# A change to a kernel

A Trainium2 kernel in raw Bass. Each change is traced through the code before it is run; then its result is given, and at the end why.

## The kernel

This version passes the check below. Parts that the changes do not touch are left out, as marked.

~~~python
from contextlib import ExitStack
import concourse.bass as bass
from concourse import mybir
F32 = mybir.dt.float32
F32R = mybir.dt.float32r
BF16 = mybir.dt.bfloat16
ALU = mybir.AluOpType
ACT = mybir.ActivationFunctionType
AX = mybir.AxisListType
P = 128
EPS_MIX = 1e-6
EPS_LN = 1e-5
NEG = -1e30
def mixer_moe_block(nc, x, W_up, conv_w, conv_b, Wq, Wk, Wv, W_ig, b_ig, W_fg, b_fg, norm_w, skip,
                    W_down, gate_w, ws_in, vs_in, ws_out, e_win, e_vin, e_wout, out):
    B, S, E = x.shape
    INNER = W_up.shape[1] // 2
# ... lines 18 to 23 left out
    NX, _, HX = e_win.shape
    NJ = NX * HX // P
    TOPK = 4
    G = 512
    NC = G // P
    HALVES = S // G
    NG = B * HALVES
    CS = S // P
    R = B * NH
    QD = Wq.shape[1]
    EARLY = B // 2
    LATE = HALVES * (B - EARLY)
    assert E == P and INNER == 2 * P and DH == 64 and NH == 4 and HX == 64 and HALVES == 2
    x_g = x.rearrange("b (f k p) e -> (b f) p k e", f=HALVES, p=P)
    out_g = out.rearrange("b (f k p) e -> (b f) p k e", f=HALVES, p=P)
# ... lines 39 to 44 stand in the diff
        def sb(name, shape, dt=F32):
            return ctx.enter_context(nc.sbuf_tensor(name, shape, dt))
        def sem(name):
            return ctx.enter_context(nc.semaphore(name))
        def sems(name, *counts):
            if not counts:
                return sem(name)
            return [sems(f"{name}_{i}", *counts[1:]) for i in range(counts[0])]
        bank = [ctx.enter_context(nc.psum_tensor(f"bank{i}", [P, 512], F32)) for i in range(8)]
        ident = sb("ident", [P, P])
        block_mask = sb("block_mask", [P, P])
        center = sb("center", [P, P])
        pair_rows = sb("pair_rows", [P, NJ, P], F32R)
# ... lines 58 to 63 left out
        gate_rows = sb("gate_rows", [NX, P])
        w_gate = sb("w_gate", [P, NX])
        w_down = sb("w_down", [P, NP, E])
        in_hi = sb("in_hi", [P, 2, NJ + 1, P], F32R)
        in_lo = sb("in_lo", [P, 2, NJ + 1, P], F32R)
        ewout = sb("ewout", [P, NJ, E])
# ... lines 70 to 97 left out
        xa = sb("xa", [P, NP, G])
        silu_z = sb("silu_z", [P, NP, G])
        xT2 = sb("xT2", [P, G])
        keyT = sb("keyT", [P, NP, G])
        vals = sb("vals", [P, NC, NH, DV])
        max_b = sb("max_b", [P, NH, G])
        D = sb("D", [P, 2, 2, 2, NP, P])
        C = sb("C", [P, 2, 2, NP, P])
        inter_w = sb("inter_w", [P, NP, G])
        keys = sb("keys", [P, 2, INNER])
        qs = sb("qs", [P, NP, G])
# ... lines 109 to 140 left out
        mixed = sb("mixed", [P, NP, G])
        y1 = sb("y1", [P, NC, E])
        st1 = sb("st1", [P, NC, 6])
        mv1 = sb("mv1", [P, NC, 2])
        ve1 = sb("ve1", [P, NC])
        rs1 = sb("rs1", [P, NC])
# ... lines 147 to 152 stand in the diff
        w_up = sb1("w_up", [P, 2 * INNER])
        qkv_block = sb1("qkv_block", [P, 3, NP, P])
        rows = sb1("rows", [8, INNER])
        v_center = sb1("v_center", [P, NP, P])
# ... lines 157 to 159 left out
        x_hi = sb1("x_hi", [P, HALVES, G], F32R)
        x_lo = sb1("x_lo", [P, HALVES, G], F32R)
        x_in = sb1("x_in", [P, HALVES, NC, E])
        x_t = sb1("x_t", [P, HALVES, G])
        xm = sb1("xm", [P, HALVES, NP, HALO + G])
        acc = sb1("acc", [P, HALVES, NP, G])
        xact = sb1("xact", [P, HALVES, 2 * NP, G])
        in_w = sb1("in_w", [P, 2, NJ + 1, P])
        pair_f = sb1("pair_f", [P, NJ, P])
        p1.close()
        yT = sb("yT", [P, G])
        yT_hi = sb("yT_hi", [P, G], F32R)
        yT_lo = sb("yT_lo", [P, G], F32R)
        ge = sb("ge", [P, NC, NX])
        ge1 = sb("ge1", [P, NC, NX])
        top = sb("top", [P, NC, 8])
        rest = sb("rest", [P, NC, NX + TOPK])
# ... lines 177 to 184 stand in the diff
        z2 = sb("z2", [P, NC, E])
        st2 = sb("st2", [P, NC, 6])
        mv2 = sb("mv2", [P, NC, 2])
        ve2 = sb("ve2", [P, NC])
        rs2 = sb("rs2", [P, NC])
        out_sb = sb("out_sb", [P, NC, E])
        x_loaded = sems("x_loaded", HALVES)
        xt_mm = sems("xt_mm", HALVES)
        xt_out = sems("xt_out", HALVES)
        x_lo_done = sems("x_lo_done", HALVES)
        up_mm = sems("up_mm", HALVES)
        up_out = sems("up_out", HALVES)
        halo_done = sem("halo_done")
        late_tap_done = sems("late_tap_done", HALVES)
        tap_done = sems("tap_done", HALVES)
        xact_done = sems("xact_done", HALVES)
        xact_stored = sems("xact_stored", HALVES)
        xt_stored = sems("xt_stored", HALVES)
        gate_x_mm = sems("gate_x_mm", HALVES)
        gate_mm = sems("gate_mm", HALVES)
# ... lines 205 to 223 left out
        key_mm, key_out = sems("key_mm", NP), sems("key_out", NP)
        val_mm, val_out = sems("val_mm", 2), sems("val_out", 2)
        qs_done = sem("qs_done")
        skip_done = sem("skip_done")
        score_mm, C_done = sems("score_mm", 2, 2), sems("C_done", 2, 2)
        keytok_mm, keytok_out = sems("keytok_mm", 2), sems("keytok_out", 2)
        u_mm, u_out = sems("u_mm", NC), sems("u_out", NC)
        upd_mm, kept_done, state_done = sems("upd_mm", NC), sems("kept_done", NC), sems("state_done", NC)
        sq_done, ssq_done = sem("sq_done"), sem("ssq_done")
        nrm_done = sems("nrm_done", 4)
        rh_done = sem("rh_done")
        hn_done = sem("hn_done")
        hnT_mm, mixed_done, hs_done = sems("hnT_mm", NP), sems("mixed_done", NP), sems("hs_done", NP)
# ... lines 237 to 241 left out
        yT_hi_done, yT_lo_done = sem("yT_hi_done"), sem("yT_lo_done")
        logit_mm, ge_done = sem("logit_mm"), sem("ge_done")
        route = sem("route")
        combT_mm, combT_out = sem("combT_mm"), sem("combT_out")
# ... lines 246 to 251 stand in the diff
        out_done = sem("out_done")
        def nth(g, per, i):
            return g * per + i + 1
        def alone(eng):
            eng.sem_inc(waited, 1)
        def groups(eng, mix, ffn, ready):
            for g in range(SCAN_GROUPS):
                mix(g, g - 1 if g else None, g % HALVES)
            ready()
            with eng.Fori(SCAN_GROUPS, NG - 2, HALVES) as g:
                mix(g, g - 1, 1)
                mix(g + 1, g, 0)
            mix(NG - 1, NG - 2, 1)
            ffn(NG - 1)
# ... lines 266 to 270 left out
        def taps_by(b, n):
            if isinstance(b, int) and b >= EARLY:
# ... lines 273 to 278 left out
        def prev(eng, s, g, per=1):
            if isinstance(g, int) and g == 0:
                return
            eng.wait_ge(s, g * per)
# ... lines 283 to 285 left out
        def _(sp):
# ... lines 287 to 292 left out
            load(rows[0:TAPS, :], conv_w, vec_in)
            for i, v in ((VB, conv_b), (VN, norm_w), (VS, skip), (VS + 1, skip)):
                load(rows[i:i + 1, :], v.rearrange("(a n) -> a n", a=1), vec_in)
# ... lines 296 to 302 left out
            load(b_i[:], b_ig.rearrange("(h a) -> h a", a=1).partition_broadcast(NC * B), mixer_w_in)
            load(b_f[:], b_fg.rearrange("(h a) -> h a", a=1).partition_broadcast(NC * B), mixer_w_in)
            load(w_down[:], W_down.rearrange("(s p) e -> p s e", p=P), mixer_w_in)
            assert n[0] == MIXER_DMAS, n[0]
            ffn_loads = [(ewout[:], e_wout.rearrange("(j t) h d -> (t h) j d", t=P // HX)), (wsout[:], ws_out)]
            for m, (w, w_shared) in enumerate(((e_win, ws_in), (e_vin, vs_in))):
                ffn_loads += [(in_w[:, m, 1:].rearrange("p j (t h) -> p (j t) h", h=HX), w.rearrange("e d h -> d e h")),
# ... lines 310 to 314 left out
            def phase1(b):
                first, last = isinstance(b, int) and b == 0, isinstance(b, int) and b == B - 1
                for f in range(HALVES):
                    if not last:
                        sp.wait_ge(xt_mm[f], b + 1)
                        sp.dma_start(x_in[:, f], x_g[HALVES * b + HALVES + f]).then_inc(x_loaded[f], 16)
                    if isinstance(b, int) and HALVES * b + f < FFN_DMAS:
# ... lines 322 to 349 left out
            def load_max(g):
                sp.dma_start(max_b[:], max_d[g].rearrange("h t -> (h t)").partition_broadcast(P)).then_inc(max_in, 16)
            def load_inter(g):
                for par in range(2):
                    sp.dma_start(inter_w[par * DH:(par + 1) * DH],
                                 inter_d[g].rearrange("(p two) t -> two p t", two=2)[par].partition_broadcast(DH)
                                 ).then_inc(inter_in, 16)
            def load_xa(g):
                sp.dma_start(xa[:], xact_d[g].rearrange("p (s t) -> p s t", t=G)[:, 0:NP]).then_inc(xa_in, 16)
            def load_z(g):
                sp.dma_start(silu_z[:], xact_d[g].rearrange("p (s t) -> p s t", t=G)[:, NP:]).then_inc(z_in, 16)
            def store_rows(dram, rows, s, f, part):
                by_chunk = dram.rearrange("(b f) h (k t) -> f k b h t", f=HALVES, k=NC)
                n = R // 2
                for k in range(NC):
                    r = k * R + part * n
                    sp.dma_start(by_chunk[f, k, batches(part)], rows[r:r + n, f]).then_inc(s, 16)
# ... lines 367 to 371 left out
            def load_decay(part):
                sp.wait_ge(decay_stored, 16 * (part + 1))
                c = slice(part * EARLY * CS, (part + 1) * EARLY * CS)
                for par in range(2):
                    for p in range(NP):
                        sp.dma_start(decay[par * DH:(par + 1) * DH, p, c],
                                     decay_d[2 * p + par, batches(part)].rearrange("b c -> (b c)").partition_broadcast(DH)
# ... lines 379 to 404 left out
            def mix(g, f, part):
                first = isinstance(g, int) and g == 0
                if isinstance(g, int) and g == 1:
# ... lines 408 to 410 left out
                sp.wait_ge(arg_sub, nth(g, 4, 3))
                if not (isinstance(g, int) and g == NG - 1):
# ... lines 413 to 421 left out
                    elif isinstance(g, int) and g == 2:
                        store_decay(1)
                        store_maxima(1, 0)
                        store_maxima(1, 1)
                        load_decay(1)
# ... lines 427 to 432 stand in the diff
                    for p in range(NP):
                        sp.wait_ge(hs_done[p], g + 1)
# ... lines 435 to 440 stand in the diff
                    sp.wait_ge(y1_done, g + 1)
# ... lines 442 to 454 stand in the diff
            pool.memset(ident[:], 0.0).then_inc(pool_const, 1)
            pool.memset(block_mask[:], 1.0).then_inc(pool_const, 1)
            pool.memset(center[:], -1.0 / DH).then_inc(pool_const, 1)
            pool.memset(pair_f[:], 0.0).then_inc(pool_const, 1)
# ... lines 459 to 461 left out
            pool.affine_select(out=ident[:], in_=ident[:], compare_op=ALU.not_equal, fill=1.0, base=0,
# ... lines 463 to 473 left out
            pool.tensor_tensor(center[:], center[:], ident[:], ALU.add).then_inc(pool_const, 1)
# ... lines 475 to 477 left out
            for m in range(3):
                for s in range(NP):
                    i = pool.tensor_tensor(qkv_block[:, m, s].rearrange("p (b d) -> p b d", d=QD), mask,
                                           qkv_small[:, m, s].unsqueeze(1).to_broadcast([P, P // QD, QD]), ALU.mult)
            i.then_inc(blocks_made, 1)
            halves = pair_f[:].rearrange("r j (t m) -> r j t m", t=P // HX)
            for part in range(2):
                pool.affine_select(out=halves, in_=halves, compare_op=ALU.not_equal, fill=1.0, base=-NX * part,
                                   pattern=[[-2, NJ], [-1, 2], [0, HX]], channel_multiplier=1).then_inc(pool_const, 1)
# ... lines 487 to 491 left out
            for m in range(2):
                pool.wait_ge(in_split, 1 + m)
                pool.tensor_tensor(in_lo[:, m], in_w[:, m], in_hi[:, m].bitcast(F32), ALU.subtract).then_inc(in_split, 1)
            pool.memset(vals[:, :, :, DH:DV], 1.0).then_inc(phase2_const, 1)
            masked = pool.to_reg(NEG)
            def args(g, kp):
# ... lines 498 to 500 left out
                for par in range(2):
                    prev(pool, C_done[kp][par], g)
                    pool.tensor_tensor(
                        D[:, kp, par],
                        a_g.rearrange("p k (s two) -> p two k s", two=2)[:, par, 2 * kp:2 * kp + 2]
                        .unsqueeze(3).to_broadcast([P, 2, NP, P]),
                        max_b[:].rearrange("p (s two) (k t) -> p two k s t", two=2, k=NC)[:, par, 2 * kp:2 * kp + 2],
                        ALU.subtract).then_inc(arg_sub, 1)
                for par in range(2):
                    pool.wait_ge(arg_sub, nth(g, 4, 2 * kp + par))
                    alone(pool)
# ... lines 512 to 516 left out
            def weigh_queries(g):
                pool.wait_ge(xa_in, 16 * (g + 1))
                pool.wait_ge(inter_in, 32 * (g + 1))
                prev(pool, u_mm[NC - 1], g)
                pool.tensor_tensor(qs[:], xa[:], inter_w[:], ALU.mult).then_inc(qs_done, 1)
            def mix(g, f, part):
                dec = decay[:].rearrange("p s (g k) -> p g k s", k=NC)[:, bass.ds(g, 1)].rearrange("p g k s -> p (g k) s")
                for k in range(NC):
                    if k:
                        pool.wait_ge(state_done[k - 1], g + 1)
                    else:
                        prev(pool, state_done[NC - 1], g)
                    if (part, k) in ((0, 0), (1, NC - 1)):
                        pool.sem_inc(kept_done[k], 1)
                    else:
                        pool.tensor_tensor(kept[:], state[:], dec[:, k, :].unsqueeze(2).to_broadcast([P, NP, 2 * DV]),
                                           ALU.mult).then_inc(kept_done[k], 1)
                    if k == 0:
                        prev(pool, down_mm, g)
                        alone(pool)
                    if k < NP:
                        pool.tensor_scalar(mixed[:, k], xa[:, k], vecs[:, k, VS:VS + 1], None, ALU.mult
                                           ).then_inc(skip_done, 1)
                    if k in (2, 3) and not (isinstance(g, int) and g == NG - 1):
                        args(g + 1, k - 2)
                for kp in range(2):
                    c = slice(2 * kp, 2 * kp + 2)
                    pool.wait_ge(nrm_done[3], nth(g, 2, kp))
                    pool.tensor_tensor(r_h[:, c].rearrange("p k h -> p (k h)"), var_h[:, c].rearrange("p k h -> p (k h)"),
                                       half[:, 0:2 * NH], ALU.pow).then_inc(rh_done, 1)
                    pool.wait_ge(rh_done, nth(g, 2, kp))
                    pool.tensor_tensor(hn[:, c].rearrange("p k (h d) -> p (k h) d", d=DH),
                                       u_sb[:, c].rearrange("p k h d -> p (k h) d")[:, :, 0:DH],
                                       r_h[:, c].rearrange("p k h -> p (k h)").unsqueeze(2).to_broadcast([P, 2 * NH, DH]),
                                       ALU.mult).then_inc(hn_done, 1)
                if not (isinstance(g, int) and g == NG - 1):
# ... lines 553 to 555 left out
                if f is not None:
# ... lines 557 to 565 left out
            pool.memset(gext[:, :, NX:NX + TOPK], -1.0).then_inc(phase2_const, 1)
            pool.memset(half[:], -0.5).then_inc(phase2_const, 1)
            pool.memset(combT[:].bitcast(F32), 0.0).then_inc(phase2_const, 1)
            pool.wait_ge(decay_in, 16 * 2 * NP)
            pool.wait_ge(phase2_const, 5)
            def ready():
# ... lines 572 to 575 left out
        def _(act):
            def copy(dst, src):
                return act.activation(dst, src, ACT.Copy)
# ... lines 579 to 586 left out
            def phase1_xt(b, f, n=0):
# ... lines 588 to 593 left out
                copy(x_t[:, f], bank[n][:]).then_inc(xt_out[f], 1)
            def phase1(b):
                first = isinstance(b, int) and b == 0
                for f in range(HALVES):
# ... lines 598 to 601 left out
                    for p in range(NP):
                        act.wait_ge(up_mm[f], b * 2 * NP + p + 1)
                        copy(xm[:, f, p, HALO:], bank[1 + p][:]).then_inc(up_out[f], 1)
# ... lines 605 to 618 left out
                    if f == 0:
                        act.wait_ge(up_out[0], b * 2 * NP + NP)
                        copy(xm[:, 1, :, 0:HALO], xm[:, 0, :, G:G + HALO]).then_inc(halo_done, 1)
# ... lines 622 to 626 left out
            def fold_parts():
                act.wait_ge(fold1_mm, 1)
                act.activation(w_key[:].rearrange("p s d -> p (s d)"), bank[5][:, 0:INNER], ACT.Copy, scale=DH ** -0.5)
                copy(v_center[:].rearrange("p s d -> p (s d)"), bank[5][:, INNER:])
                copy(w_up_t[:].rearrange("p s d -> p (s d)"), bank[6][:, 0:INNER])
                n8, small = 2 * NH * NP, bank[6][:, INNER:]
                copy(g_pad[:, 0:NP, :, R - NH:R], small[:, 0:n8].rearrange("p (s t h) -> p s t h", s=NP, t=2))
                copy(g_v[:].rearrange("p s d -> p (s d)"), small[:, n8:2 * n8])
                copy(w_gate[:], small[:, 2 * n8:2 * n8 + NX]).then_inc(fold1_out, 1)
            def fold_products():
                act.wait_ge(fold2_mm, 1)
                copy(w_val[:], bank[7][:, 0:INNER])
                copy(g_pad[:, NP, :, R - NH:R],
                     bank[7][:, INNER:INNER + 2 * NH].rearrange("p (t h) -> p t h", t=2)).then_inc(weights_ready, 1)
            def mix_front(g):
                for p in range(NP):
                    act.wait_ge(key_mm[p], g + 1)
                    prev(act, keytok_mm[1], g)
                    copy(keyT[:, p], bank[1 + p][:]).then_inc(key_out[p], 1)
                act.wait_ge(val_mm[0], g + 1)
                copy(vals[:, 0:2, :, 0:DH].rearrange("p k h d -> p (k h) d"),
                     bank[3][:].rearrange("p (q d) -> p q d", d=DH)).then_inc(val_out[0], 1)
            def decays(g):
                for q in range(4):
                    act.wait_ge(arg_masked, nth(g, 4, q))
# ... lines 652 to 680 left out
            def mix(g, f, part):
                first, second = (isinstance(g, int) and g == i for i in range(2))
                if isinstance(f, int) and f == 0:
# ... lines 684 to 686 left out
                if f is not None:
                    ffn_head(f)
                for j in range(NJ + 1):
                    if f is not None:
# ... lines 691 to 693 left out
                    if j in U_SLOT:
# ... lines 695 to 698 left out
                        if k == 0:
                            prev(act, hn_done, g, 2)
                        copy(u_sb[:, k].rearrange("p h d -> p (h d)"), bank[3][:, 0:NH * DV]).then_inc(u_out[k], 1)
                        if k % 2:
                            c = slice(k - 1, k + 1)
                            act.wait_ge(u_out[k], g + 1)
                            if k == 1:
                                prev(act, ssq_done, g, 2)
                            else:
                                act.wait_ge(ssq_done, nth(g, 2, 0))
# ... lines 709 to 711 left out
                last = isinstance(g, int) and g == NG - 1
# ... lines 713 to 716 left out
                if not last:
                    decays(g + 1)
                if not last:
                    mix_front(g + 1)
            def ffn_head(f):
                act.wait_ge(yT_mm, f + 1)
                prev2(act, z2_done, f)
                copy(yT[:], bank[7][:]).then_inc(yT_out, 1)
                copy(yT_hi[:], bank[7][:]).then_inc(yT_hi_done, 1)
                if isinstance(f, int) and f == 0:
                    scan_logs(1)
                act.wait_ge(logit_mm, f + 1)
                act.activation(ge[:].rearrange("p k e -> p (k e)"), bank[6][:, 0:NC * NX], ACT.Exp,
                               scale=-1.0).then_inc(ge_done, 1)
# ... lines 731 to 738 stand in the diff
                act.activation(s_in[:, j % 2], bank[4][:], ACT.Silu).then_inc(silu_done, 1)
            def ffn(f):
                ffn_head(f)
                for j in range(NJ + 1):
                    ffn_slot(f, j)
            def late_xm(h):
                b, f = late_half(h)
                act.wait_ge(tap_done[f], taps_by(b, 0))
                for p in range(NP):
                    act.wait_ge(up_mm[f], b * 2 * NP + p + 1)
                    copy(xm[:, f, p, HALO:], bank[LATE_UP[p]][:]).then_inc(up_out[f], 1)
# ... lines 750 to 752 left out
                for p in range(NP):
                    act.wait_ge(up_out[f], b * 2 * NP + p + 1)
                    act.activation(acc[:, f, p], xm[:, f, p, 0:G], ACT.Identity, bias=vecs[:, p, VB:VB + 1],
# ... lines 756 to 758 left out
            def late_xact(h):
                b, f = late_half(h)
                phase1_xact(*late_half(h - 1))
                if f == 0 and h < LATE:
                    act.wait_ge(up_out[0], b * 2 * NP + NP)
                    copy(xm[:, 1, :, 0:HALO], xm[:, 0, :, G:G + HALO]).then_inc(halo_done, 1)
# ... lines 765 to 782 left out
            def scan_ends(s):
                act.wait_ge(ends_mm, s + 1)
                copy(end_rows[:].rearrange("r k t f -> r (k t f)"), ends_bank(s)[0:R, 0:NC * 2 * HALVES]).then_inc(act_scan, 1)
# ... lines 786 to 816 left out
            for h in (2, 3):
                copy(max_b[:, h], bank[(1, 2, 3, 0)[h]][:]).then_inc(max_in, 4)
# ... lines 819 to 821 left out
            copy(inter_w[:, 0], bank[3][:]).then_inc(inter_in, 16)
# ... lines 823 to 827 left out
            groups(act, mix, ffn, lambda: None)
        @block.vector
        def _(dve):
# ... lines 831 to 833 left out
            dve.tensor_tensor(up_lo[:], w_up[:], up_hi[:].bitcast(F32), ALU.subtract).then_inc(up_split, 1)
# ... lines 835 to 837 left out
            def x_low(b, f):
                dve.wait_ge(xt_out[f], b + 1)
                dve.tensor_tensor(x_lo[:, f], x_t[:, f], x_hi[:, f].bitcast(F32), ALU.subtract
# ... lines 841 to 891 left out
            def scan_chunks(s):
# ... lines 893 to 899 left out
                dve.tensor_tensor(flat_rows(rows_a), flat_rows(pre_i), flat_rows(lfc), ALU.subtract).then_inc(dve_scan, 1)
# ... lines 901 to 907 left out
            def scan_carry(s):
# ... lines 909 to 923 left out
                dve.tensor_tensor(rows_decay[:], carry_rows[:, 0:CS], end_max[:], ALU.subtract).then_inc(dve_scan, 1)
            def scan_maxima(s):
# ... lines 926 to 936 left out
                dve.tensor_scalar(neg_end[:], last_max, -1.0, None, ALU.mult).then_inc(dve_scan, 1)
                dve.tensor_tensor(flat_rows(rows_floor), flat_rows(lfc), flat_rows(run_max), ALU.add).then_inc(dve_scan, 1)
            def back(s, n):
                dve.wait_ge(back_mm, 2 * BACK if s else n + 1)
                d = (a_tok, w_tok, floor_tok)[n][:].rearrange("p b f k h -> p f k b h")
                rows = back_bank(s, n)[:, 0:CS * R].rearrange("p (f k b h) -> p f k b h", f=HALVES, k=NC, b=B)
# ... lines 943 to 972 left out
            def weigh_scores(g, kp):
                for par in range(2):
                    dve.wait_ge(D_done, nth(g, 4, 2 * kp + par))
# ... lines 976 to 981 left out
            def weigh_keys(g, kp, part):
                dve.wait_ge(keytok_mm[kp], g + 1)
                n = 1 if kp and part else 2
                dve.tensor_tensor(keys[:, 0:n].rearrange("p k (h d) -> p (k h) d", d=DH),
                                  bank[0][:, 0:n * INNER].rearrange("p (q d) -> p q d", d=DH),
                                  of_group(w_tok, g)[:, 2 * kp:2 * kp + n, :].rearrange("p k h -> p (k h)")
                                  .unsqueeze(2).to_broadcast([P, n * NH, DH]), ALU.mult).then_inc(keytok_out[kp], 1)
# ... lines 989 to 1004 left out
            def head_scale(g, kp):
# ... lines 1006 to 1008 left out
                dve.scalar_tensor_tensor(nrm[:, c], total, -1.0, total, ALU.mult, ALU.max).then_inc(nrm_done[0], 1)
# ... lines 1010 to 1013 left out
                dve.scalar_tensor_tensor(nrm2[:, c], nrm1[:, c], EPS_MIX, nrm1[:, c], ALU.mult, ALU.mult
# ... lines 1015 to 1020 left out
                dve.scalar_tensor_tensor(var_h[:, c], ssq[:, c], 1.0 / DH, nrm2[:, c], ALU.mult, ALU.add
                                         ).then_inc(nrm_done[3], 1)
            def gate_heads(g):
                dve.wait_ge(skip_done, nth(g, NP, NP - 1))
                dve.wait_ge(z_in, 16 * (g + 1))
                for p in range(NP):
                    dve.wait_ge(hnT_mm[p], g + 1)
                    dve.scalar_tensor_tensor(mixed[:, p], bank[1 + p][:], vecs[:, p, VN:VN + 1], mixed[:, p],
                                             ALU.mult, ALU.add).then_inc(mixed_done[p], 1)
                for p in range(NP):
                    dve.wait_ge(mixed_done[p], g + 1)
                    dve.tensor_tensor(mixed[:, p], mixed[:, p], silu_z[:, p], ALU.mult
                                      ).then_inc(hs_done[p], 1)
            flat = lambda t: t[:].rearrange("p k e -> p (k e)")
            def statistics(g, src, st, mv, ve, st_s, mv_s, ve_s):
# ... lines 1036 to 1039 left out
                alone(dve)
# ... lines 1041 to 1045 left out
            def normalise(dst, src, mv, rs, s):
                for k in range(NC):
                    i = dve.tensor_scalar(dst[:, k], src[:, k], mv[:, k, 0:1], rs[:, k:k + 1], ALU.subtract, ALU.mult)
# ... lines 1049 to 1071 left out
            def mix(g, f, part):
                first = isinstance(g, int) and g == 0
# ... lines 1074 to 1076 left out
                if f is not None:
                    routing(f, 0)
                for j in range(NJ + 2):
                    if f is not None:
                        ffn_slot(f, j)
                    if isinstance(g, int):
                        scan_steps(g, j)
                    for what, arg in DVE_SLOT.get(j, ()):
                        if first:
                            late(LATE_STEPS.get((what, arg), 0))
                        if what == "route":
                            if f is not None:
                                routing(f, arg)
                        else:
                            {"C": weigh_scores, "K": lambda g, kp: weigh_keys(g, kp, part),
                             "S": lambda g, k: update_state(g, k, part), "R": head_scale}[what](g, arg) \
                                if arg is not None else gate_heads(g)
# ... lines 1094 to 1099 left out
                if f is not None:
                    ffn_sum(f)
                mixer_norm(g)
                if not (isinstance(g, int) and g == NG - 1):
                    mix_front(g + 1)
                yT_low(g)
                if f is not None:
                    ffn_norm(f)
# ... lines 1108 to 1113 stand in the diff
                if part == 0:
                    dve.wait_ge(ge_done, f + 1)
                    dve.tensor_scalar(ge1[:], ge[:], 1.0, None, ALU.add).then_inc(route, 1)
                    after(1)
                    dve.reciprocal(gext[:, :, 0:NX], ge1[:]).then_inc(route, 1)
                elif part == 1:
                    after(2)
                    alone(dve)
                    for k in range(NC):
                        i = dve.max(top[:, k], gext[:, k])
                    i.then_inc(route, 1)
                    after(3)
                    dve.memset(top[:, :, TOPK:8], -1.0).then_inc(route, 1)
                    after(4)
                    alone(dve)
                    for k in range(NC):
                        i = dve.match_replace(rest[:, k], top[:, k], gext[:, k], 0.0)
                    i.then_inc(route, 1)
                elif part == 2:
                    after(5)
                    dve.tensor_tensor(chosen[:], gext[:, :, 0:NX], rest[:, :, 0:NX], ALU.subtract).then_inc(route, 1)
                    after(6)
                    dve.tensor_reduce(csum[:], chosen[:], AX.X, ALU.add).then_inc(route, 1)
# ... lines 1137 to 1149 stand in the diff
                    dve.wait_ge(silu_done, nth(f, NJ + 1, j))
                    dve.wait_ge(vin_mm, nth(f, NJ + 1, j))
                    if j >= 3:
                        dve.wait_ge(h2_done, nth(f, NJ, j - 3))
                    dst = h2 if j == 0 else h1
# ... lines 1155 to 1162 stand in the diff
                dve.wait_ge(z2_done, f + 2)
                statistics(f, z2, st2, mv2, ve2, st2_done, mv2_done, ve2_done)
            def ffn_norm(f):
                dve.wait_ge(rs2_done, f + 1)
                prev(dve, out_stored, f, 16)
                normalise(out_sb, z2, mv2, rs2, out_done)
            def ffn(f):
                routing(f, 0)
                for j in range(NJ + 2):
# ... lines 1172 to 1181 left out
            groups(dve, mix, ffn, lambda: None)
        @block.tensor
        def _(pe):
            pe.wait_ge(pool_const, IDENT)
            def fold_parts():
# ... lines 1187 to 1189 left out
                for s in range(NP):
# ... lines 1191 to 1194 left out
                    pe.transpose(bank[6][:, c], w_up[:, c], ident[:])
# ... lines 1196 to 1199 left out
                pe.transpose(small[:, 2 * n8:2 * n8 + NX], gate_rows[:], ident[0:NX, 0:NX]).then_inc(fold1_mm, 1)
# ... lines 1201 to 1224 left out
            def phase1_xt(b, f, n=0):
# ... lines 1226 to 1228 left out
                elif not (isinstance(b, int) and b == 0):
                    pe.wait_ge(xt_out[1], b)
                for k in range(NC):
                    i = pe.transpose(bank[n][:, k * P:(k + 1) * P], x_in[:, f, k], ident[:])
                i.then_inc(xt_mm[f], 1)
            def phase1_up(b, f, q):
                if f:
                    pe.wait_ge(up_out[0], b * 2 * NP + q + 1)
                elif not (isinstance(b, int) and b == 0):
# ... lines 1238 to 1348 left out
            def key_tokens(g, kp, part):
                pe.wait_ge(state_done[1] if kp else val_out[1], g + 1)
                for k in range(1 if kp and part else 2):
                    for p in range(NP):
                        i = pe.transpose(bank[0][:, k * INNER + p * P:k * INNER + (p + 1) * P],
                                         keyT[:, p, (2 * kp + k) * P:(2 * kp + k + 1) * P], ident[:])
                i.then_inc(keytok_mm[kp], 1)
            def chunk(g, k, part):
                kp, kk = k // 2, k % 2
                pe.wait_ge(u_out[k - 1] if k else val_out[0], g + 1)
                if k == 0:
                    if isinstance(g, int) and g == 0:
# ... lines 1361 to 1363 left out
                    prev(pe, state_done[NC - 1], g)
# ... lines 1365 to 1386 left out
            def head_transposes(g):
                pe.wait_ge(hn_done, nth(g, 2, 1))
                if isinstance(g, int) and g == 2:
                    pe.wait_ge(back_out, 2 * BACK)
                for p in range(NP):
                    pe.wait_ge(C_done[1][p], g + 1)
                    for k in range(NC):
                        i = pe.transpose(bank[1 + p][:, k * P:(k + 1) * P], hn[:, k, p * P:(p + 1) * P], ident[:])
# ... lines 1395 to 1406 left out
            def ffn_head(f):
                pe.wait_ge(Y_done, f + 1)
                prev2(pe, z2_done, f)
                for k in range(NC):
                    i = pe.transpose(bank[7][:, k * P:(k + 1) * P], Y[:, k], ident[:])
                i.then_inc(yT_mm, 1)
            def ffn_logits(f):
                pe.wait_ge(yT_out, f + 1)
                for k in range(NC):
                    i = pe.matmul(bank[6][:, k * NX:(k + 1) * NX], yT[:, k * P:(k + 1) * P], w_gate[:], start=True, stop=True)
                i.then_inc(logit_mm, 1)
            def ffn_in(f, j):
                for m, (done, free) in enumerate(((hin_mm, silu_done), (vin_mm, h1_done))):
                    if j:
                        pe.wait_ge(free, nth(f, NJ + 1, j - 1))
# ... lines 1422 to 1425 left out
                    pe.matmul(o, in_lo[:, m, j], yT_hi[:], start=False, stop=False)
                    if j == 0 and m == 0:
                        pe.wait_ge(yT_lo_done, f + 1)
                    pe.matmul(o, in_hi[:, m, j], yT_lo[:], start=False, stop=True).then_inc(done, 1)
# ... lines 1430 to 1437 stand in the diff
                    pe.wait_ge(h2_done, nth(f, NJ, j - 2))
                else:
                    pe.wait_ge(combT_out, f + 1)
                pe.matmul(bank[6][:], pair_rows[:, j - 1], combT[:], start=True, stop=True).then_inc(bc_mm, 1)
            def ffn_out(f, j):
                if j:
                    pe.wait_ge(h2_done, nth(f, NJ, j - 1))
                else:
                    pe.wait_ge(h1_done, nth(f, NJ + 1, 0))
                w = ewout[:, j - 1] if j else wsout[:]
                for k in range(NC):
                    i = pe.matmul(bank[7][:, k * P:(k + 1) * P], h2[:, j % 2, k * P:(k + 1) * P], w,
                                  start=(j == k == 0), stop=(j == NJ), skip_group_check=True)
                if j == NJ:
                    i.then_inc(o_mm, 1)
            def ffn_slot(f, j):
                if j == 2:
# ... lines 1455 to 1461 stand in the diff
            def late_steps(what, arg):
                if (what, arg) == ("C", 0):
                    late_first(4)
                elif (what, arg) == ("K", 1):
# ... lines 1466 to 1483 left out
            def mix(g, f, part):
                first = isinstance(g, int) and g == 0
                if f is not None:
# ... lines 1487 to 1493 left out
                if f is not None:
                    ffn_logits(f)
                for j in range(NJ + 3):
                    if isinstance(g, int):
                        scan_steps(g, j)
                    if f is not None:
                        ffn_slot(f, j)
                    for what, arg in PE_SLOT.get(j, ()):
                        {"S": scores, "K": lambda g, kp: key_tokens(g, kp, part),
                         "C": lambda g, k: chunk(g, k, part), "D": down}[what](g, arg) \
                            if arg is not None else head_transposes(g)
                        if first:
                            late_steps(what, arg)
                if not (isinstance(g, int) and g == NG - 1):
                    mix_front(g + 1)
            def stay_warm(f, n):
                pe.wait_ge(silu_done, (f + 1) * (NJ + 1))
                for i in range(n):
                    pe.matmul(bank[4][:], in_hi[:, 0, 0], yT_hi[:], start=True, stop=True)
            def ffn(f):
# ... lines 1514 to 1516 left out
                for j in range(NJ + 3):
                    ffn_slot(f, j)
            def back(s, n):
                pe.wait_ge(act_scan, s * ACT_SCAN + SCAN_INTER + 1 + n) if n else pe.wait_ge(dve_scan, s * DVE_SCAN + 6)
                for f in range(HALVES):
                    i = pe.transpose(back_bank(s, n)[:, f * P:(f + 1) * P], (rows_a, rows_w, rows_floor)[n][:, f], ident[:])
                i.then_inc(back_mm, 1)
            def scan_ends(s):
                pe.wait_ge(dve_scan, s * DVE_SCAN + 6)
                for k in range(NC):
                    i = pe.matmul(ends_bank(s)[0:R, k * 2 * HALVES:(k + 1) * 2 * HALVES], ident[:, k * R:(k + 1) * R],
                                  ends[:].rearrange("p t f -> p (t f)"), start=(k == 0), stop=True, skip_group_check=True)
                i.then_inc(ends_mm, 1)
            def scan_carry(s):
# ... lines 1531 to 1533 left out
                for k in range(NC):
                    i = pe.matmul(ends_bank(s)[k * R:(k + 1) * R, NC * 2 * HALVES:NC * 2 * HALVES + HALVES],
                                  ident[0:R, 0:R], carried[:, k], start=True, stop=True, skip_group_check=True)
# ... lines 1537 to 1557 left out
            for h in range(NH):
                if h == NH - 1:
                    pe.wait_ge(back_out, 1)
                for k in range(NC):
                    i = pe.matmul(bank[(1, 2, 3, 0)[h]][:, k * P:(k + 1) * P],
                                  ident[:, k * R + h:k * R + h + 1].to_broadcast([P, P]), run_max[:, 0],
# ... lines 1564 to 1570 left out
            for p in range(NP):
                for k in range(NC):
                    for par in range(2):
                        r = k * R + 2 * p + par
                        i = pe.matmul(bank[(3, 0)[p]][par * DH:(par + 1) * DH, k * P:(k + 1) * P],
                                      ident[:, r:r + 1].to_broadcast([P, DH]), rows_inter[:, 0],
# ... lines 1577 to 1587 left out
            groups(pe, mix, ffn, lambda: None)
PE_SLOT = {0: (("C", 0),), 1: (("C", 1), ("S", 1), ("K", 1)), 2: (("C", 2),), 3: (("C", 3),),
           6: (("H", None),), 8: (("D", 0),), 9: (("D", 1),)}
DVE_SLOT = {0: (("route", 1), ("S", 0), ("route", 2)), 1: (("S", 1), ("route", 3), ("C", 1), ("K", 1)), 2: (("S", 2), ("R", 0)),
# ... lines 1592 to 1599 left out
SCAN_DECAY = 10
SCAN_MAX = 12
DVE_SCAN = 14
SCAN_DECAY_EXP = 5
SCAN_INTER = 7
# ... lines 1605 to 1610 stand in the diff
        'L0_attn_W_down', 'L0_ffn_gate_w', 'L0_ffn_ws_in', 'L0_ffn_vs_in', 'L0_ffn_ws_out', 'L0_ffn_e_win',
        'L0_ffn_e_vin', 'L0_ffn_e_wout']
_OUTS = [((8, 1024, 128), 'float32')]
def kernel(**inputs):
# ... lines 1615 to 1620 left out
    for name in _INS:
        a = _np.ascontiguousarray(inputs[name])
        arrays[f"in_{name}_dram"] = a
        args.append(nc.dram_tensor(f"in_{name}_dram", a.shape, _mybir.dt.from_np(a.dtype), kind="ExternalInput").ap())
    for i, (shape, dtype) in enumerate(_OUTS):
        dt = _mybir.dt.from_np(_np.dtype(dtype))
        args.append(nc.dram_tensor(f"out_{i}_dram", shape, dt, kind="ExternalOutput").ap())
# ... lines 1628 to 1630 left out
~~~

## The check

Each version is built for the chip and then run in the instruction-level simulator with its race detector on. The run must end, and the outputs must be finite and agree with the reference within bounds. A version can fail by a data race, a semaphore race, a deadlock, NaN or inf, wrong values, a read of memory that it has not written, or a refusal by the build. The simulator fills memory that was never written with NaN and refuses most reads of bytes that still belong to an earlier tile.

## Change 1, to the kernel above

~~~diff
--- before.py
+++ after.py
@@ -39,6 +39,7 @@
     xact_d = nc.dram_tensor("xact_scratch", [NG, P, 2 * NP * G], F32).ap()
     xt_d = nc.dram_tensor("xt_scratch", [NG, P, G], F32).ap()
     max_d = nc.dram_tensor("max_scratch", [NG, NH, G], F32).ap()
+    weight_d = nc.dram_tensor("weight_scratch", [NG, NX - NX_MM, G], F32).ap()
     inter_d = nc.dram_tensor("inter_scratch", [NG, NH, G], F32).ap()
     decay_d = nc.dram_tensor("decay_scratch", [NH, B, CS], F32).ap()
     with ExitStack() as ctx:
@@ -147,6 +148,7 @@
         Y = sb("Y", [P, NC, E])
         gext = sb("gext", [P, NC, NX + TOPK])
         combT = sb("combT", [P, G], F32R)
+        full_rows = sb("full_rows", [3 * NX, G])
         p1 = ExitStack()
         def sb1(name, shape, dt=F32):
             return p1.enter_context(nc.sbuf_tensor(name, shape, dt))
@@ -177,8 +179,8 @@
         chosen = sb("chosen", [P, NC, NX])
         csum = sb("csum", [P, NC])
         crec = sb("crec", [P, NC])
-        comb = sb("comb", [P, NC, NX])
-        comb2 = sb("comb2", [P, NC, 2 * NX], F32R)
+        comb3 = sb("comb3", [P, NC, 3 * NX])
+        row_b = sb("row_b", [P, 2, (NX - NX_MM) // 4, G])
         s_in = sb("s_in", [P, 2, G])
         h1 = sb("h1", [P, 2, G])
         h2 = sb("h2", [P, 2, G])
@@ -246,6 +248,7 @@
         hin_mm, vin_mm = sem("hin_mm"), sem("vin_mm")
         silu_done, h1_done = sem("silu_done"), sem("h1_done")
         bc_mm, h2_done = sem("bc_mm"), sem("h2_done")
+        weight_stored, row_in = sem("weight_stored"), sems("row_in", 2)
         o_mm = sem("o_mm")
         z2_done, st2_done, mv2_done, ve2_done = sem("z2_done"), sem("st2_done"), sem("mv2_done"), sem("ve2_done")
         rs2_done = sem("rs2_done")
@@ -427,6 +430,8 @@
                     sp.wait_ge(skip_done, nth(g, NP, NP - 1))
                     sp.wait_ge(score_mm[1][1], g + 1)
                     load_xa(g + 1)
+                    if f is not None:
+                        weight_rows(f)
                     if first:
                         late(5)
                         late(6)
@@ -435,6 +440,8 @@
                     load_z(g + 1)
                     if first:
                         late(7)
+                if isinstance(g, int) and g == NG - 1:
+                    weight_rows(f)
                 if f is not None:
                     store(f)
                 if not (isinstance(g, int) and g == NG - 1):
@@ -442,13 +449,27 @@
                     sp.dma_start(x_res[:], x_g[g + 1]).then_inc(x_res_in, 16)
                 if first:
                     late_xact(LATE)
+            def weight_rows(f):
+                sp.wait_ge(combT_out, f + 1)
+                alone(sp)
+                sp.dma_start(weight_d[f], full_rows[2 * NX + NX_MM:]).then_inc(weight_stored, 16)
+                sp.wait_ge(weight_stored, 16 * (f + 1))
+                prev(sp, h2_done, f, NJ)
+                alone(sp)
+                for i in range(2):
+                    for t in range(2):
+                        rows = weight_d[f].rearrange("(i n t) x -> i t n x", i=2, t=2)[i, t]
+                        sp.dma_start(row_b[t * HX:(t + 1) * HX, i], rows.partition_broadcast(HX)).then_inc(row_in[i], 16)
+            def last(f):
+                weight_rows(f)
+                store(f)
             def store(f):
                 sp.wait_ge(out_done, f + 1)
                 sp.dma_start(out_g[f], out_sb[:]).then_inc(out_stored, 16)
             def ready():
                 sp.wait_ge(max_stored, 32 * HALVES * NC)
                 sp.wait_ge(rows_stored, 32 * HALVES * NC)
-            groups(sp, mix, store, ready)
+            groups(sp, mix, last, ready)
             sp.wait_ge(out_stored, 16 * NG)
         @block.gpsimd
         def _(pool):
@@ -731,8 +752,10 @@
             def ffn_slot(f, j):
                 if j == 2:
                     act.wait_ge(combT_mm, f + 1)
-                    prev(act, bc_mm, f, NJ)
-                    copy(combT[0:2 * NX], bank[6][0:2 * NX, :]).then_inc(combT_out, 1)
+                    prev(act, bc_mm, f, NJ_MM)
+                    prev(act, weight_stored, f, 16)
+                    copy(combT[0:2 * NX], bank[6][0:2 * NX, :])
+                    copy(full_rows[2 * NX:], bank[6][2 * NX:3 * NX, :]).then_inc(combT_out, 1)
                 act.wait_ge(hin_mm, nth(f, NJ + 1, j))
                 if j >= 2:
                     act.wait_ge(h1_done, nth(f, NJ + 1, j - 2))
@@ -1108,6 +1131,7 @@
             def yT_low(f):
                 dve.wait_ge(yT_hi_done, f + 1)
                 dve.tensor_tensor(yT_lo[:], bank[7][:], yT_hi[:].bitcast(F32), ALU.subtract).then_inc(yT_lo_done, 1)
+            comb, comb2 = comb3[:, :, 2 * NX:], comb3[:, :, 0:2 * NX].bitcast(F32R)
             def routing(f, part):
                 def after(n):
                     dve.wait_ge(route, f * ROUTE + n)
@@ -1137,13 +1161,13 @@
                     after(7)
                     dve.reciprocal(crec[:], csum[:]).then_inc(route, 1)
                     after(8)
-                    dve.tensor_tensor(comb[:], chosen[:], crec[:].unsqueeze(2).to_broadcast([P, NC, NX]), ALU.mult
+                    dve.tensor_tensor(comb, chosen[:], crec[:].unsqueeze(2).to_broadcast([P, NC, NX]), ALU.mult
                                       ).then_inc(route, 1)
                 else:
                     after(9)
-                    dve.tensor_copy(comb2[:, :, 0:NX], comb[:]).then_inc(route, 1)
+                    dve.tensor_copy(comb2[:, :, 0:NX], comb).then_inc(route, 1)
                     after(10)
-                    dve.tensor_tensor(comb2[:, :, NX:], comb[:], comb2[:, :, 0:NX].bitcast(F32), ALU.subtract
+                    dve.tensor_tensor(comb2[:, :, NX:], comb, comb2[:, :, 0:NX].bitcast(F32), ALU.subtract
                                       ).then_inc(route, 1)
             def ffn_slot(f, j):
                 if j <= NJ:
@@ -1155,8 +1179,14 @@
                     dve.tensor_tensor(dst[:, j % 2], s_in[:, j % 2], bank[5][:], ALU.mult).then_inc(h1_done, 1)
                 if j >= 2:
                     dve.wait_ge(h1_done, nth(f, NJ + 1, j - 1))
-                    dve.wait_ge(bc_mm, nth(f, NJ, j - 2))
-                    dve.tensor_tensor(h2[:, (j - 1) % 2], h1[:, (j - 1) % 2], bank[6][:], ALU.mult).then_inc(h2_done, 1)
+                    if j - 1 <= NJ_MM:
+                        dve.wait_ge(bc_mm, nth(f, NJ_MM, j - 2))
+                        row = bank[6][:]
+                    else:
+                        i, n = divmod(j - 2 - NJ_MM, 2)
+                        dve.wait_ge(row_in[i], 32 * (f + 1))
+                        row = row_b[:, i, n]
+                    dve.tensor_tensor(h2[:, (j - 1) % 2], h1[:, (j - 1) % 2], row, ALU.mult).then_inc(h2_done, 1)
             def ffn_sum(f):
                 dve.wait_ge(o_mm, f + 1)
                 dve.tensor_tensor(flat(z2), bank[7][:], flat(Y), ALU.add).then_inc(z2_done, 1)
@@ -1430,8 +1460,9 @@
             def combine_transposes(f):
                 pe.wait_ge(route, (f + 1) * ROUTE)
                 pe.wait_ge(ge_done, f + 1)
+                alone(pe)
                 for k in range(NC):
-                    i = pe.transpose(bank[6][0:2 * NX, k * P:(k + 1) * P], comb2[:, k].bitcast(F32), ident[:])
+                    i = pe.transpose(bank[6][0:3 * NX, k * P:(k + 1) * P], comb3[:, k], ident[:])
                 i.then_inc(combT_mm, 1)
             def combine_rows(f, j):
                 if j > 1:
@@ -1455,7 +1486,7 @@
                     combine_transposes(f)
                 if j <= NJ:
                     ffn_in(f, j)
-                if 2 <= j <= NJ + 1:
+                if 2 <= j <= NJ_MM + 1:
                     combine_rows(f, j - 1)
                 if j >= 2:
                     ffn_out(f, j - 2)
@@ -1605,6 +1636,8 @@
 ACT_SCAN = 10
 BACK = 3
 ROUTE = 11
+NJ_MM = 4
+NX_MM = 8
 WARM = 20
 _INS = ['L0_attn_x', 'L0_attn_W_up', 'L0_attn_conv_w', 'L0_attn_conv_b', 'L0_attn_Wq', 'L0_attn_Wk', 'L0_attn_Wv',
         'L0_attn_W_ig', 'L0_attn_b_ig', 'L0_attn_W_fg', 'L0_attn_b_fg', 'L0_attn_norm_w', 'L0_attn_skip',
~~~

### Trace

1. The diff, in its order.
- `weight_d`: DRAM scratch `[NG, NX - NX_MM, G]`.
- `full_rows` `[3 * NX, G]`, allocated before `p1`.
- `comb` and `comb2` become slices of `comb3` `[P, NC, 3 * NX]`; `row_b` `[P, 2, (NX - NX_MM) // 4, G]` is new.
- Semaphores `weight_stored` and `row_in[0..1]`.
- SP `mix` calls `weight_rows(f)` between `load_xa` and the `load_z` waits, or after that block for the last g; the tail uses `last`.
- `weight_rows` stores 8 rows to DRAM and reads them back broadcast.
- ACT slot 2: two copies out of bank 6, with waits on `bc_mm` (now `NJ_MM` per group) and `weight_stored`.
- DVE routing: writes go to views of `comb3`.
- DVE `ffn_slot`: row from bank 6 for expert pairs 1 to 4, from `row_b` for 5 to 8.
- PE: transpose of 3 * NX rows into bank 6; `combine_rows` only for `2 <= j <= NJ_MM + 1`.
- `NJ_MM = 4`, `NX_MM = 8`.

2. Shapes. NX is not printed, but `"(i n t) x"` with i=2, t=2 on NX-8 rows, and DVE indices `divmod(j - 2 - NJ_MM, 2)` running to i=1, fit NX=16, NJ=8. Then `full_rows[2 * NX + NX_MM:]` is rows 40 to 47, eight rows, equal to `weight_d[f]`. Pair J=j-1 takes experts 2(J-1)+t. For J=5, i=0, n=0, experts 8 and 9; for J=8, i=1, n=1, row 4+2+t, experts 14 and 15. The halves `t * HX` match `pair_f`'s layout. Values are right.

3. Are the new operands legal? The transpose has 48 output partitions and 128 columns per k, 512 fp32 in all, one bank. ACT reads `bank[6][32:48]` and writes `full_rows[32:48]`, both starting on quadrant 1. The `comb2` view bitcasts 4 bytes to 4 bytes, so the DVE output still has dtype F32R. The transpose reads plain F32, as the earlier bitcast did. DMA touches only SBUF and DRAM. These hold.

4. Does the single `combT_out` increment cover both ACT copies? It sits on the second copy. ACT's queue is strict FIFO by the Trainium skill's PSUM page, and the increment fires when its own instruction completes. That the first copy is then complete is the ordering `fold_parts` also relies on, with three copies ahead of its `fold1_out`. No separate fault follows from the printed lines, though the skill does not state completion order for ACT.

5. Counts. `combT_out`: one per f. `weight_stored`: 16 per f; ACT's `prev(act, weight_stored, f, 16)` guards `full_rows`. `row_in[i]`: two DMAs of 16, so 32 per f, waited as `32 * (f + 1)`. The next f's DMAs start only after `prev(sp, h2_done, f, NJ)`, so f=1 waits for 8, all multiplies of f=0. Hence `row_b` has its write-after-read guard and no early completion of a later f fills the count. `bc_mm`: 4 per f; DVE waits `nth(f, 4, 0..3)`, ACT waits 4f. All agree.

6. Can SP block itself? In mix(1), f=0, SP waits `combT_out >= 1`. That needs ACT slot 2, PE slot 2 and routing. The SP loads after it, `load_z(g+1)`, serve the next group. DVE at slot 6 needs `row_in[0]`, which SP supplies before waiting on `hs_done`. For g=NG-1 the call follows the skipped block. The tail does `weight_rows` then `store`. No cycle appears in the printed lines; SP lines 408 to 421 are left out.

7. Bank 6. The PE transpose waits `ge_done`, after ACT's read of the logits. `combine_rows` J=1 waits `combT_out`; J=2 to 4 wait the previous `h2_done`. The last bank-6 read is now J=4, earlier than before. The next logits come after `yT_out`, following the previous group's final `h2_done` waits in `ffn_out`. Closed.

8. What did the removed `bc_mm` wait for J>=5 also protect? `h2` has two slots. DVE writes `h2[:, J % 2]` in slot j=J+1, while PE reads the old contents in `ffn_out(f, J-2)`, at PE slot J. Formerly DVE waited for `combine_rows(J)`, issued in PE slot J+1, after that `ffn_out`. The Trainium skill's tensor page says matmuls start and complete in program order, so that wait ordered the read before the write.

9. Is there a substitute at J=5, 6, 7? DVE slot J+1 is 6, 7, 8, all `<= NJ`, so the slot first waits `vin_mm` for index J+1. PE issues that in slot J+1, after slot J's `ffn_out(J-2)`. At J=5: `vin_mm` of index 6 follows `ffn_out(3)`, the reader of `h2[:, 1]`. Closed, and likewise J=6 and 7.

10. J=8 is DVE slot 9. There `if j <= NJ` is false, so no `vin_mm` or `silu_done` wait. The remaining waits are `h1_done`, `nth(f, 9, 8)`, incremented by DVE itself, and `row_in[1] >= 32 * (f + 1)`. The write goes to `h2[:, 0]`. The previous reader of `h2[:, 0]` is `ffn_out(f, 6)`, with `h2[:, j % 2]`, issued in PE slot 8 after `ffn_in(f, 8)`.

11. What does DVE know of PE then? The latest is `vin_mm` of index 8, in `ffn_in(f, 8)`, which precedes `ffn_out(f, 6)` in the same slot. It proves only `ffn_out(f, 5)` done. `row_in[1]` comes from SP, which waited on `combT_out` and the previous group's `h2_done`. `silu_done` traces to `hin_mm` of index 8. `ffn_out` increments only at `j == NJ`, through `o_mm`. So no printed chain puts the four reads of `ffn_out(f, 6)` before the write for J=8.

12. Could an interleaved step close it? In `mix`, PE slot 8 has `("D", 0)` after the FFN part, but the DVE slots near 8 and 9 are left out. The last `ffn(NG - 1)` has no mixer steps. Its hidden tail follows `for j in range(NJ + 2)`; nothing printed suggests a wait on PE inside slot 9. The read usually comes first in time, which hides wrong values but is not an ordering.

13. Space grows by 2 KiB for `full_rows`, 8 KiB for `row_b` and 256 bytes for `comb3` over both replaced tensors; the total cannot be formed. `row_b` overlays closed `p1` memory; the waits separating late phase-1 work are largely unseen.

14. Weighing: the indices, counts and new handshakes hold. The dropped `bc_mm` wait leaves `h2[:, 0]` at J=8 unordered against the PE reads of `ffn_out(f, 6)` in every FFN group, a write-after-read race that an ordering-based detector should report on any schedule. Space and the `p1` overlay are lesser unknowns. The forecast is a data race.

Verdict before the run: it fails with a data race (chance of passing: 8 in 100).

### Result

The version failed with a data race.

~~~text
RaceCondition: Single-core race (core 0)
WRITE(h2) without proper synchronization with prior op READ(h2) which is PE instruction #950, but this WRITE is only synchronized with PE instructions through #949.
Prior Instruction I-4841 :  PE Matmult wait:S[h2_done]>=6 out=[dt.float32@bank7_set:[[512, 128], [1, 128]]] in=[dt.float32@ewout_set+640:[[1024, 128], [1, 128]], dt.float32@h2_set:[[1024, 128], [1, 128]]] start_tensor_calc=False stop_tensor_calc=False tile_size=(128, 128) tile_position=(0, 0) 
Current Instruction I-2443 : DVE TensorTensor wait:S[row_in_1]>=32 out=[dt.float32@h2_set:[[1024, 128], [1, 512]]] in=[dt.float32@h1_set:[[1024, 128], [1, 512]], dt.float32@row_b_set+1536:[[2048, 128], [1, 512]]] op=AluOpType.mult  update:S[h2_done]++1
~~~

## Trying a fix

Step 11 found it: `ewout_set+640` and PE's `h2_done>=6` identify `ffn_out(0, 6)`, starting with PE #950; `row_b_set+1536` and DVE's `row_in_1>=32` identify pair 8's write. A signal from that reader's last matmul, waited for before the write, orders the two. Pairs 5 to 7 retain `vin_mm`.

~~~diff
--- before.py
+++ after.py
@@ -250,4 +250,5 @@
         bc_mm, h2_done = sem("bc_mm"), sem("h2_done")
         weight_stored, row_in = sem("weight_stored"), sems("row_in", 2)
+        h2_read = sem("h2_read")
         o_mm = sem("o_mm")
         z2_done, st2_done, mv2_done, ve2_done = sem("z2_done"), sem("st2_done"), sem("mv2_done"), sem("ve2_done")
@@ -1186,4 +1187,6 @@
                         i, n = divmod(j - 2 - NJ_MM, 2)
                         dve.wait_ge(row_in[i], 32 * (f + 1))
+                        if j == NJ + 1:
+                            dve.wait_ge(h2_read, f + 1)
                         row = row_b[:, i, n]
                     dve.tensor_tensor(h2[:, (j - 1) % 2], h1[:, (j - 1) % 2], row, ALU.mult).then_inc(h2_done, 1)
@@ -1480,4 +1483,6 @@
                     i = pe.matmul(bank[7][:, k * P:(k + 1) * P], h2[:, j % 2, k * P:(k + 1) * P], w,
                                   start=(j == k == 0), stop=(j == NJ), skip_group_check=True)
+                if j == NJ - 2:
+                    i.then_inc(h2_read, 1)
                 if j == NJ:
                     i.then_inc(o_mm, 1)
~~~

The last matmul of `ffn_out(f, 6)` raises `h2_read` once per group, and DVE waits for `f + 1` before pair 8 overwrites `h2[:, 0]`. The reader needs only pair 6, so no cycle arises. The increments all come from PE in group order, in the loop as well. The risks are one more semaphore in an unprinted total and a second fault hidden by the first, such as `row_b` over closed `p1` memory. A pass is likely. Chance of passing: 85 in 100.

The patched version passed the check.

The pass confirms that one increment of `h2_read` per group, on the last matmul of `ffn_out(f, 6)`, orders pair 8's write after the reader's four matmuls. The patch cures the race and keeps the whole change; it gives up only the overlap of that write with those reads. Neither the semaphore total nor `row_b` over closed `p1` memory failed the check. The patched version was not run on a chip.

## Why change 1 failed

Deciding rule, from the message: a write must be synchronised with the earlier read of the same bytes. Before the change, DVE's wait on `bc_mm` for `combine_rows(f, 8)` in PE slot 9 supplied this, since `ffn_out(f, 6)` stands in slot 8 and matmuls complete in program order, as step 8 says. The Trainium skill's overview calls unsynchronised access by independent engines a real hazard, so a chip could be harmed; not run.

The trace in hindsight. The forecast before the first run was right. Steps 10 and 11 decided it; step 9 rightly clears J=5 to 7.

Step 13 is false in "256 bytes for `comb3` over both replaced tensors": the old pair took 256 + 512 bytes and `comb3` takes 4*48*4 = 768, so growth is zero. Step 4 is false in "three copies ahead of its `fold1_out`": five ACT instructions precede the incrementing one.

Step 12's "usually comes first in time" is a guess. Step 6, and the hidden tail in step 12, rested on left-out lines; the message settles that no left-out line orders this pair in group 0, and says nothing of the last `ffn(NG - 1)`. The pass of the patched version settles space and the `p1` overlay for the check only.

To carry over. When an operand moves from a matmul result to a DMA-loaded buffer, list which other PE reads the dropped matmul semaphore ordered, and check each trip separately, above all the last, where a guard such as `if j <= NJ` removes the substitute wait.
